# A change to a kernel

A Trainium2 kernel in raw Bass. Each change is traced through the code before it is run; then its result is given, and at the end why.

## The inputs

From the reference program:

~~~python
kernel_name = 'mk_flamingo_gated_d1_seqx_r2_b1d803'
~~~

The reference program's inputs, by name, type and shape:

~~~text
x: float32 [16, 512, 512]
ctx_1024: float32 [16, 512, 512]
mask_BxS2_if1: int32 [16, 512]
g_xattn: float32 [1]
g_ffn: float32 [1]
L0_xattn_Wq: float32 [512, 512]
L0_xattn_bq: float32 [512]
L0_xattn_Wk: float32 [512, 512]
L0_xattn_bk: float32 [512]
L0_xattn_Wv: float32 [512, 512]
L0_xattn_bv: float32 [512]
L0_xattn_Wo: float32 [512, 512]
L0_xattn_bo: float32 [512]
L0_ffn_W_r: float32 [512, 512]
L0_ffn_W_k: float32 [512, 512]
L0_ffn_W_v: float32 [512, 512]
L0_ffn_mu_r: float32 [512]
L0_ffn_mu_k: float32 [512]
~~~

## The kernel

This version passes the check below. Parts that the changes do not touch are left out, as marked.

~~~python
from contextlib import ExitStack
import numpy as np
import concourse.bass as bass
from concourse import mybir
ALU = mybir.AluOpType
ACT = mybir.ActivationFunctionType
F32 = mybir.dt.float32
F32R = mybir.dt.float32r
I32 = mybir.dt.int32
P = 128
HEADS = 16
LN_EPS = 1e-5
MASKED = -1e30
RSQRT_SEED = float(0x5F3759DF)
def wait(engine, semaphore, count):
    if not isinstance(count, int) or count > 0:
        engine.wait_ge(semaphore, count)
def stand_alone(engine, semaphore, b):
    if not isinstance(b, int):
        engine.sem_inc(semaphore, 1)
def exact_product(nc, out, stationary, moving, steps, first=True, last=True):
    for n in steps:
        (s_high, s_low), (m_high, m_low) = stationary(n), moving(n)
        nc.tensor.matmul(out, s_high, m_high, start=first and n == steps[0], stop=False)
        nc.tensor.matmul(out, s_high, m_low, start=False, stop=False)
        done = nc.tensor.matmul(out, s_low, m_high, start=False, stop=last and n == steps[-1])
    return done
def attention_phase(nc, x, ctxT, mask, g_xattn, wqT, bq, wkT, bk, wvT, bv, woT, bo, x1):
    B, S, D = x.shape
    H = HEADS
    DH = D // H
    SCALE = float(DH) ** -0.5
    T = S // P
    K = D // P
    HG = P // DH
    PARTS = P // DH
    assert T == 4 and K == 4 and HG == 4 and PARTS == 4
    SEG = [P * t * (t + 1) // 2 for t in range(T + 1)]
    PT_AT = {0: 0, 1: 512, 3: 896, 2: 1024}
    PT_SETS = [[0], [1, 3], [2]]
    PT_COLS = [(0, 512), (512, 1024), (1024, 1280)]
    with ExitStack() as ctx:
        def sb(name, shape, dt=F32):
            return ctx.enter_context(nc.sbuf_tensor(name, shape, dt))
        def psum(name):
            return ctx.enter_context(nc.psum_tensor(name, [P, 512], F32))
        def sem(name):
            return ctx.enter_context(nc.semaphore(name))
# ... lines 49 to 100 left out
        q_high, k_high = sem("q_high"), sem("k_high")
        q_low, k_low = sem("q_low"), sem("k_low")
        v_copied = sem("v_copied")
        q_stacked = [sem(f"q_stacked{n}") for n in range(2)]
        k_stacked = [sem(f"k_stacked{n}") for n in range(2)]
        mask_loaded = sem("mask_loaded")
        mask_ready = sem("mask_ready")
        bias_ready = sem("bias_ready")
        scores_done = sem("scores_done")
        scores_read = sem("scores_read")
        exp_done = sem("exp_done")
        pt_done = sem("pt_done")
        pt_act = sem("pt_act")
        pt_dve = sem("pt_dve")
        values_done = sem("values_done")
        inv_step = sem("inv_step")
        norm_spread = sem("norm_spread")
        norm_done = sem("norm_done")
        norm_copied = sem("norm_copied")
        normalised = sem("normalised")
        attn_high = sem("attn_high")
        attn_low = sem("attn_low")
        res_loaded = [sem(f"res_loaded{n}") for n in range(2)]
        res_ready = sem("res_ready")
        o_added = sem("o_added")
        x1_stored = [sem(f"x1_stored{n}") for n in range(2)]
        def room(tensor, n):
            flat = tensor[:].rearrange("p a b -> p (a b)")[:, K * D * n:K * D * (n + 1)]
            return flat.rearrange("p (k n) -> p k n", k=K)
        w_raw = {"q": room(probsT, 0), "k": room(probsT, 1), "v": room(probs, 0), "o": room(probsT, 0)}
        SETS = 3 * H
        TILES = T * H
        LN = 14
        STATS_ORDER = (2, 3, 0, 1)
        BANK = {"q": (1, 1, 1, 1), "k": (0, 0, 1, 0), "v": (1, 0, 1, 0), "o": (0, 0, 1, 0), "x": (1, 0, 1, 0)}
        def proj(kind, n):
            return proj_ps[BANK[kind][n]]
        block = ctx.enter_context(nc.Block())
        def x_tile(m):
            return tile_in[m] if m < 2 else x_io[m - 2]
        def stacked_count(b, g):
            return 64 * (K // 2) * b + 64 * (g // 2 + 1)
        @block.sync
        def _(sp):
            def peek_x(b, n):
                sp.wait_ge(c_low, K * b)
                stand_alone(sp, sp_turns, b)
                sp.dma_start(tile_in[n][:], x[b, P * (n + 2):P * (n + 3)]).then_inc(x_peeked[n], 16)
            def load_x(b, m):
                if m >= 2:
                    wait(sp, x1_stored[m % 2], 32 * (b - 1))
                    wait(sp, xt_done, T * b)
                elif not isinstance(b, int) or b > 0:
                    sp.wait_ge(bn_done, T * b + m + 1)
                stand_alone(sp, sp_turns, b)
                sp.dma_start(x_tile(m)[:], x[b, P * m:P * m + P]).then_inc(x_loaded[m], 16)
            def load_c(b, k):
                if k < 2:
                    sp.wait_ge(xt_done, T * b + k + 1)
                else:
                    sp.wait_ge(c_low, K * b + k - 1)
                stand_alone(sp, sp_turns, b)
                sp.dma_start(tile_in[k % 2][:], ctxT[b, P * k:P * k + P]).then_inc(c_loaded[k % 2], 16)
            def load_mask(b):
                wait(sp, bias_ready, 7 * b)
                stand_alone(sp, sp_turns, b)
                sp.dma_start(mask_row[:].bitcast(I32), mask[b].partition_broadcast(P)).then_inc(mask_loaded, 16)
            def stack(b, g, low_done, stacks, parts, stacked):
                sp.wait_ge(low_done, K * b + g + 1)
                stand_alone(sp, sp_turns, b)
                wait(sp, scores_done, SETS * b + 3 * HG * (g - 1))
                for p in range(PARTS):
                    sp.dma_start(stacks[g % 2][DH * p:DH * p + DH, :, :].bitcast(F32),
                                 staged[parts[p]][:].bitcast(F32)).then_inc(stacked[g % 2], 16)
            def stack_q(b, g):
                stack(b, g, q_low, q_stack, (0, 0, 1, 1), q_stacked)
            def stack_k(b, g):
                stack(b, g, k_low, k_stack, (0, 1, 0, 1), k_stacked)
            def load_residual(b, m, last):
                if m >= 2 or last:
                    sp.wait_ge(x1_stored[m % 2], 32 * b + (16 if m >= 2 else 0))
                else:
                    sp.wait_ge(xt_done, T * (b + 1) + m + 3)
                stand_alone(sp, sp_turns, b)
                sp.dma_start(x_io[m % 2][:], x[b, P * m:P * m + P]).then_inc(res_loaded[m % 2], 16)
            def store_x1(b, m):
                sp.wait_ge(o_added, T * b + m + 1)
                stand_alone(sp, sp_turns, b)
                sp.dma_start(x1[b, P * m:P * m + P], x_io[m % 2][:]).then_inc(x1_stored[m % 2], 16)
            def iteration(i, has_prev, has_next):
                if has_next:
                    peek_x(i + 1, 0)
                    peek_x(i + 1, 1)
                stack_k(i, 1)
                if has_prev:
                    load_residual(i - 1, 0, not has_next)
                    load_residual(i - 1, 1, not has_next)
                if has_next:
                    load_mask(i + 1)
                    load_x(i + 1, 0)
                    load_x(i + 1, 1)
                stack_q(i, 2)
                if has_prev:
                    store_x1(i - 1, 0)
                stack_k(i, 2)
                if has_prev:
                    load_residual(i - 1, 2, False)
                    store_x1(i - 1, 1)
                    load_residual(i - 1, 3, False)
                    store_x1(i - 1, 2)
                    store_x1(i - 1, 3)
                if has_next:
                    load_x(i + 1, 2)
                    load_x(i + 1, 3)
                stack_q(i, 3)
                if has_next:
                    load_c(i + 1, 0)
                stack_k(i, 3)
                if has_next:
                    load_c(i + 1, 1)
                    load_c(i + 1, 2)
                    load_c(i + 1, 3)
                    stack_q(i + 1, 0)
                    stack_k(i + 1, 0)
                    stack_q(i + 1, 1)
            for m in range(T):
                load_x(0, m)
            sp.dma_start(w_raw["q"], wqT).then_inc(w_loaded["q"], 16)
            for k in range(2):
                load_c(0, k)
            sp.dma_start(w_raw["k"], wkT).then_inc(w_loaded["k"], 16)
            for n, col in enumerate((bq, bk, bv)):
                sp.dma_start(columns[:, n, :], col).then_inc(small_loaded, 16)
            sp.dma_start(gate[:], g_xattn.partition_broadcast(P)).then_inc(small_loaded, 16)
            sp.dma_start(bo_gated[:], bo.partition_broadcast(P)).then_inc(small_loaded, 16)
            load_mask(0)
            sp.dma_start(w_raw["v"], wvT).then_inc(w_loaded["v"], 16)
            load_c(0, 2)
            load_c(0, 3)
            sp.wait_ge(w_low, 1)
            sp.dma_start(w_raw["o"], woT).then_inc(w_loaded["o"], 16)
            stack_q(0, 0)
            stack_k(0, 0)
            stack_q(0, 1)
            iteration(0, False, True)
            with sp.Fori(1, B - 1) as i:
                iteration(i, True, True)
            iteration(B - 1, True, False)
            for m in range(2):
                load_residual(B - 1, m, True)
            for m in range(T):
                store_x1(B - 1, m)
                if m < 2:
                    load_residual(B - 1, m + 2, True)
            for n in range(2):
                sp.wait_ge(x1_stored[n], 32 * B)
        @block.gpsimd
        def _(pool):
# ... lines 259 to 265 left out
            def mask_to_bias(b):
                pool.wait_ge(mask_loaded, 16 * (b + 1))
                stand_alone(pool, pool_turns, b)
                nc.gpsimd.tensor_scalar(mask_row[:], mask_row[:].bitcast(I32), 0, MASKED, ALU.is_equal,
                                        ALU.mult).then_inc(mask_ready, 1)
            def add_residual_bias(b, m):
                pool.wait_ge(res_loaded[m % 2], 16 * (T // 2 * b + m // 2 + 1))
                nc.gpsimd.tensor_tensor(x_io[m % 2][:], x_io[m % 2][:], bo_gated[:], ALU.add).then_inc(res_ready, 1)
# ... lines 274 to 295 left out
            def apply_layernorm(b, m):
                pool.wait_ge(x_loaded[m], 16 * (b + 1))
                stand_alone(pool, pool_turns, b)
                nc.gpsimd.tensor_scalar(x_tile(m)[:], x_tile(m)[:], moments[:, m, 0:1], newton[:, 1, m:m + 1],
                                        ALU.subtract, ALU.mult).then_inc(ln_applied, 1)
            def low_part_c(b, k):
                pool.wait_ge(c_high, K * b + k + 1)
                nc.gpsimd.tensor_tensor(cT[1][:, k, :], tile_in[k % 2][:], cT[0][:, k, :].bitcast(F32),
                                        ALU.subtract).then_inc(c_low, 1)
            def iteration(i, has_prev, has_next):
                if has_prev:
                    spread_inverse(i - 1, 3)
                    add_residual_bias(i - 1, 0)
                    add_residual_bias(i - 1, 1)
                if has_next:
                    mask_to_bias(i + 1)
                spread_inverse(i, 0)
                if has_next:
                    invert_deviation(i + 1)
                if has_prev:
                    add_residual_bias(i - 1, 2)
                if has_next:
                    apply_layernorm(i + 1, 0)
                if has_prev:
                    add_residual_bias(i - 1, 3)
                if has_next:
                    apply_layernorm(i + 1, 1)
                spread_inverse(i, 1)
                if has_next:
                    apply_layernorm(i + 1, 2)
                    apply_layernorm(i + 1, 3)
                    for k in range(K):
                        low_part_c(i + 1, k)
                spread_inverse(i, 2)
# ... lines 330 to 344 left out
            pool.wait_ge(pool_const, 5)
            iteration(0, False, True)
            with pool.Fori(1, B - 1) as i:
                iteration(i, True, True)
            iteration(B - 1, True, False)
            spread_inverse(B - 1, 3)
            for m in range(T):
                add_residual_bias(B - 1, m)
        @block.scalar
        def _(act):
            def high_part_x(b, m):
                act.wait_ge(xt_done, T * b + m + 1)
                wait(act, q_done, K * b)
                nc.scalar.copy(xT[0][:, :, P * m:P * m + P], proj("x", m)[:].rearrange("p (k n) -> p k n", k=K)
                               ).then_inc(xt_high, 1)
            def high_part_c(b, k):
                act.wait_ge(c_loaded[k % 2], 16 * (K // 2 * b + k // 2 + 1))
                wait(act, k_done, K * b)
                nc.scalar.copy(cT[0][:, k, :], tile_in[k % 2][:]).then_inc(c_high, 1)
            def high_part_q(b, g):
                act.wait_ge(q_done, K * b + g + 1)
                if g > 0:
                    act.wait_ge(k_stacked[(g - 1) % 2], stacked_count(b, g - 1))
                else:
                    wait(act, k_stacked[1], 64 * (K // 2) * b)
                nc.scalar.activation(staged[0][:], proj("q", g)[:], ACT.Identity, bias=columns[:, 0, g:g + 1]
                                     ).then_inc(q_high, 1)
            def high_part_k(b, g):
                act.wait_ge(k_done, K * b + g + 1)
                act.wait_ge(q_stacked[g % 2], stacked_count(b, g))
                nc.scalar.activation(staged[0][:], proj("k", g)[:], ACT.Identity, bias=columns[:, 1, g:g + 1]
                                     ).then_inc(k_high, 1)
            def copy_v(b, m):
                act.wait_ge(v_done, T * b + m + 1)
                wait(act, values_done, K * b)
                nc.scalar.copy(v[:, m, :], proj("v", m)[:]).then_inc(v_copied, 1)
            def copy_norm(b, t):
                act.wait_ge(norm_done, K * b + t + 1)
                nc.scalar.copy(norm[:], norm_ps[:]).then_inc(norm_copied, 1)
            def high_part_attn(b, t):
                act.wait_ge(normalised, K * b + t + 1)
                wait(act, o_done, T * b)
                nc.scalar.activation(attn[0][:, t, :], norm[:], ACT.Identity, bias=columns[:, 2, t:t + 1]
                                     ).then_inc(attn_high, 1)
            def transposed(b, h, n):
                act.wait_ge(pt_done, SETS * b + 3 * h + n + 1)
                wait(act, values_done, K * b + h // HG)
                lo, hi = PT_COLS[n]
                nc.scalar.copy(probsT[:, h % HG, lo:hi], pt_ps[n % 2][:, 0:hi - lo]).then_inc(pt_act, 1)
            def exponent(b, h, t):
                act.wait_ge(scores_read, TILES * b + T * h + t + 1)
                here = probs[:, h % 2, SEG[t]:SEG[t + 1]]
                at = (h // HG, t, h % HG)
                nc.scalar.activation(here, here, ACT.Exp, bias=least[:, at[0], at[1], at[2]:at[2] + 1], scale=-1.0,
                                     accum_out=sums[:, at[0], at[1], at[2]:at[2] + 1]).then_inc(exp_done, 1)
            def after(i, s, has_prev, has_next):
                if s == 0:
                    high_part_k(i, 1)
                if s == 1:
                    copy_v(i, 0)
                    if has_prev:
                        high_part_attn(i - 1, 3)
                    copy_v(i, 1)
                if s == 2:
                    copy_v(i, 2)
                    copy_v(i, 3)
                if s == 3:
                    high_part_q(i, 2)
                if s == 4:
                    high_part_k(i, 2)
                if s == 6:
                    high_part_attn(i, 0)
                if s == 7:
                    high_part_q(i, 3)
                if 8 <= s <= 11 and has_next:
                    high_part_x(i + 1, s - 8)
                if s == 8:
                    high_part_k(i, 3)
                if 9 <= s <= 12 and has_next:
                    high_part_c(i + 1, s - 9)
                if s == 10:
                    high_part_attn(i, 1)
                if s == 12 and has_next:
                    high_part_q(i + 1, 0)
                if s == 13 and has_next:
                    high_part_k(i + 1, 0)
                if s == 14:
                    high_part_attn(i, 2)
                    if has_next:
                        high_part_q(i + 1, 1)
            def iteration(i, has_prev, has_next):
                for s in range(H):
                    before = (i, s - 1) if s > 0 else (i - 1, H - 1)
                    exponent(i, s, 0)
                    exponent(i, s, 1)
                    if s > 0 or has_prev:
                        transposed(*before, 0)
                    if s % HG == 1 and (s > 1 or has_prev):
                        copy_norm(*((i, s // HG - 1) if s > 1 else (i - 1, K - 1)))
                    exponent(i, s, 2)
                    exponent(i, s, 3)
                    if s > 0 or has_prev:
                        transposed(*before, 2)
                    after(i, s, has_prev, has_next)
            def split_weights(n, name):
                act.wait_ge(w_loaded[name], 16)
                nc.scalar.copy(w[name][0][:], w_raw[name]).then_inc(w_high, 1)
# ... lines 452 to 459 left out
            act.wait_ge(small_loaded, 16 * 5)
            high_part_q(0, 0)
            high_part_k(0, 0)
            split_weights(2, "v")
            high_part_q(0, 1)
            nc.scalar.activation(gate[:], gate[:], ACT.Tanh).then_inc(gate_ready, 1)
            split_weights(3, "o")
            iteration(0, False, True)
            with act.Fori(1, B - 1) as i:
                iteration(i, True, True)
            iteration(B - 1, True, False)
            for n in (0, 2):
                transposed(B - 1, H - 1, n)
# ... lines 473 to 475 left out
        def _(dve):
            def layernorm_stats(b, n):
                m = STATS_ORDER[n]
                if m < 2 or isinstance(b, int) and b == 0:
                    dve.wait_ge(x_loaded[m], 16 * (b + 1))
                    tile = x_tile(m)
                else:
                    dve.wait_ge(x_peeked[m - 2], 16 * b)
                    tile = tile_in[m - 2]
# ... lines 485 to 492 left out
            def low_part_x(b, m):
                dve.wait_ge(xt_high, T * b + m + 1)
                nc.vector.tensor_tensor(xT[1][:, :, P * m:P * m + P], proj("x", m)[:].rearrange("p (k n) -> p k n", k=K),
                                        xT[0][:, :, P * m:P * m + P].bitcast(F32), ALU.subtract).then_inc(xt_low, 1)
            def low_part_q(b, g):
                dve.wait_ge(q_high, K * b + g + 1)
                nc.vector.scalar_tensor_tensor(out=staged[1][:], in0=proj("q", g)[:], scalar=columns[:, 0, g:g + 1],
                                               in1=staged[0][:].bitcast(F32), op0=ALU.add, op1=ALU.subtract
                                               ).then_inc(q_low, 1)
            def low_part_k(b, g):
                dve.wait_ge(k_high, K * b + g + 1)
                nc.vector.scalar_tensor_tensor(out=staged[1][:], in0=proj("k", g)[:], scalar=columns[:, 1, g:g + 1],
                                               in1=staged[0][:].bitcast(F32), op0=ALU.add, op1=ALU.subtract
                                               ).then_inc(k_low, 1)
            def build_bias(b, t):
                dve.wait_ge(mask_ready, b + 1)
# ... lines 509 to 513 left out
            def bias_scores(b, h, t):
# ... lines 515 to 521 left out
                if t != 1 or h == 0:
                    stand_alone(dve, dve_turns, b)
                at = P if t == 1 else 0
                width = P * (t + 1)
                nc.vector.tensor_tensor_reduce(
# ... lines 527 to 529 left out
            def transposed(b, h):
                dve.wait_ge(pt_done, SETS * b + 3 * h + 2)
                wait(dve, values_done, K * b + h // HG)
                lo, hi = PT_COLS[1]
                nc.vector.tensor_copy(probsT[:, h % HG, lo:hi], pt_ps[1][:, 0:hi - lo]).then_inc(pt_dve, 1)
            def invert_sums(b, t):
                dve.wait_ge(exp_done, TILES * b + T * HG * (t + 1))
                nc.vector.scalar_tensor_tensor(out=live[:], in0=least[:, t], scalar=-MASKED / 100, in1=sums[:, t],
                                               op0=ALU.is_lt, op1=ALU.mult).then_inc(inv_step, 1)
                dve.wait_ge(inv_step, 2 * (K * b + t) + 1)
                wait(dve, norm_spread, K * b + t)
                nc.vector.reciprocal(inverse[:], live[:]).then_inc(inv_step, 1)
            def normalise(b, t):
                dve.wait_ge(norm_copied, K * b + t + 1)
                dve.wait_ge(values_done, K * b + t + 1)
                nc.vector.tensor_tensor(norm[:], value_ps[:], norm[:], ALU.mult).then_inc(normalised, 1)
            def low_part_attn(b, t):
                dve.wait_ge(attn_high, K * b + t + 1)
                nc.vector.scalar_tensor_tensor(out=attn[1][:, t, :], in0=norm[:], scalar=columns[:, 2, t:t + 1],
                                               in1=attn[0][:, t, :].bitcast(F32), op0=ALU.add, op1=ALU.subtract
                                               ).then_inc(attn_low, 1)
            def add_output(b, m):
                dve.wait_ge(o_done, T * b + m + 1)
                dve.wait_ge(res_ready, T * b + m + 1)
                nc.vector.scalar_tensor_tensor(out=x_io[m % 2][:], in0=proj("o", m)[:], scalar=gate[:, 0:1],
                                               in1=x_io[m % 2][:], op0=ALU.mult, op1=ALU.add).then_inc(o_added, 1)
            def between(i, s, has_prev, has_next):
                if s == 0 and has_prev:
                    invert_sums(i - 1, 3)
                if s == 1:
                    low_part_k(i, 1)
                    if has_prev:
                        normalise(i - 1, 3)
                if s == 2 and has_prev:
                    low_part_attn(i - 1, 3)
                if s == 4:
                    low_part_q(i, 2)
                    if has_prev:
                        add_output(i - 1, 0)
                    invert_sums(i, 0)
                if s == 5:
                    low_part_k(i, 2)
                    if has_prev:
                        add_output(i - 1, 1)
                if s == 6:
                    normalise(i, 0)
                    if has_prev:
                        add_output(i - 1, 2)
                if s == 7:
                    low_part_attn(i, 0)
                    if has_prev:
                        add_output(i - 1, 3)
                if s == 8:
                    low_part_q(i, 3)
                    invert_sums(i, 1)
                if 9 <= s <= 12 and has_next:
                    low_part_x(i + 1, s - 9)
                if s == 9:
                    low_part_k(i, 3)
                if s == 10:
                    normalise(i, 1)
                if s == 11:
                    low_part_attn(i, 1)
                if s == 12:
                    invert_sums(i, 2)
                if s == 13 and has_next:
                    low_part_q(i + 1, 0)
                if s == 14:
                    normalise(i, 2)
                    if has_next:
                        low_part_k(i + 1, 0)
                if s == 15:
                    low_part_attn(i, 2)
                    if has_next:
                        low_part_q(i + 1, 1)
            def iteration(i, has_prev, has_next):
                for s in range(H):
                    rebuild = has_next and s == H - 1
                    for t in range(3):
                        bias_scores(i, s, t)
                        if rebuild and t > 0:
                            build_bias(i + 1, t - 1)
                    between(i, s, has_prev, has_next)
                    bias_scores(i, s, 3)
                    if rebuild:
                        build_bias(i + 1, 2)
                        build_bias(i + 1, 3)
                    if s > 0:
                        transposed(i, s - 1)
                    elif has_prev:
                        transposed(i - 1, H - 1)
                    if s < 4 and has_next:
                        layernorm_stats(i + 1, s)
                        if s == 3:
                            aggregate_stats(i + 1)
            def split_weights(n, name):
                dve.wait_ge(w_high, n + 1)
                nc.vector.tensor_tensor(w[name][1][:], w_raw[name], w[name][0][:].bitcast(F32),
                                        ALU.subtract).then_inc(w_low, 1)
# ... lines 629 to 634 left out
            split_weights(1, "k")
            low_part_q(0, 0)
            low_part_k(0, 0)
            split_weights(2, "v")
            low_part_q(0, 1)
            split_weights(3, "o")
            dve.wait_ge(w_low, 4)
            dve.wait_ge(pool_const, 5)
            for t in range(T):
                build_bias(0, t)
            iteration(0, False, True)
            with dve.Fori(1, B - 1) as i:
                iteration(i, True, True)
            iteration(B - 1, True, False)
            transposed(B - 1, H - 1)
            invert_sums(B - 1, 3)
            normalise(B - 1, 3)
            low_part_attn(B - 1, 3)
            for m in range(T):
                add_output(B - 1, m)
        @block.tensor
        def _(pe):
            def scores(b, h, c):
# ... lines 658 to 663 left out
                for t in ((0, 1), (2,), (3,))[c]:
                    at = P if t == 1 else 0
                    last = nc.tensor.matmul(bank[:, at:at + P * (t + 1)], q_stack[g % 2][:, j, P * t:P * t + P],
                                            k_stack[g % 2][:, j, 0:P * (t + 1)], start=True, stop=True)
                last.then_inc(scores_done, 1)
            def transpose_probs(b, h, n):
                if n == 0:
                    pe.wait_ge(exp_done, TILES * b + T * (h + 1))
                if n == 1:
                    wait(pe, pt_dve, H * b + h)
                else:
                    wait(pe, pt_act, 2 * (H * b + h) + n // 2)
                for k in PT_SETS[n]:
# ... lines 677 to 679 left out
                                                   probs[:, h % 2, SEG[t] + P * k:SEG[t] + P * k + P], ident[:])
                last.then_inc(pt_done, 1)
            def transpose_inverse(b, t):
                pe.wait_ge(norm_spread, K * b + t + 1)
                wait(pe, norm_copied, K * b + t)
                for n in range(T):
                    last = nc.tensor.transpose(norm_ps[:, P * n:P * n + P], norm[:, P * n:P * n + P], ident[:])
                last.then_inc(norm_done, 1)
            def values(b, t):
                pe.wait_ge(pt_act, 2 * H * b + 2 * HG * (t + 1))
                pe.wait_ge(pt_dve, H * b + HG * (t + 1))
                if t == 0:
                    pe.wait_ge(v_copied, T * (b + 1))
                wait(pe, normalised, K * b + t)
                for k in range(T):
                    for j in range(HG):
                        last = nc.tensor.matmul(value_ps[DH * j:DH * j + DH, P * k:S],
                                                v[:, k, P * t + DH * j:P * t + DH * j + DH],
                                                probsT[:, j, PT_AT[k]:PT_AT[k] + S - P * k],
                                                start=(k == 0), stop=(k == T - 1), skip_group_check=True)
                last.then_inc(values_done, 1)
            def product(kind, n, k, stationary, moving, done):
                last = exact_product(nc, proj(kind, n)[:], stationary, moving, [k], k == 0, k == K - 1)
                if k == K - 1:
                    last.then_inc(done, 1)
            def project_q(b, g, k, has_prev=True):
                if k == 0 and g == 0:
                    pe.wait_ge(xt_low, T * (b + 1))
                elif k == 0 and g == 1:
                    pe.wait_ge(q_low, K * b + 1)
                elif k == 0 and g == 2:
                    pe.wait_ge(v_copied, T * b + 3)
                elif k == 0 and has_prev:
                    pe.wait_ge(o_added, T * b - 1)
                elif k == 0:
                    pe.wait_ge(k_low, K * b + 3)
                product("q", g, k, lambda k: [part[:, k, P * g:P * g + P] for part in w["q"]],
                        lambda k: [part[:, k, :] for part in xT], q_done)
            def project_k(b, g, k, has_prev=True):
                if k == 0 and g == 0:
                    pe.wait_ge(c_low, K * (b + 1))
                    pe.wait_ge(xt_low, T * (b + 1))
                elif k == 0 and g == 1:
                    pe.wait_ge(k_low, K * b + 1)
                elif k == 0 and g == 2:
                    pe.wait_ge(q_low, K * b + 3)
                elif k == 0 and has_prev:
                    pe.wait_ge(o_added, T * b)
                elif k == 0:
                    pe.wait_ge(v_copied, T * (b + 1))
                product("k", g, k, lambda k: [part[:, k, P * g:P * g + P] for part in w["k"]],
                        lambda k: [part[:, k, :] for part in cT], k_done)
            def project_v(b, m, k):
                if k == 0 and m == 0:
                    pe.wait_ge(q_low, K * b + 2)
                elif k == 0 and m == 1:
                    pe.wait_ge(k_low, K * b + 2)
                elif k == 0:
                    pe.wait_ge(v_copied, T * b + m - 1)
                product("v", m, k, lambda k: [part[:, k, P * m:P * m + P] for part in cT],
                        lambda k: [part[:, k, :] for part in w["v"]], v_done)
            def project_o(b, m, k, has_next=True):
                if k == 0 and m == 0:
                    pe.wait_ge(attn_low, K * (b + 1))
                    if has_next:
                        pe.wait_ge(v_copied, T * (b + 2))
                    else:
                        pe.wait_ge(k_low, K * (b + 1))
                elif k == 0 and m == 2 and has_next:
                    pe.wait_ge(k_low, K * (b + 1) + 3)
                elif k == 0 and m == 2:
                    pe.wait_ge(q_low, K * (b + 1))
                elif k == 0:
                    pe.wait_ge(o_added, T * b + (1 if m == 1 else 2))
                product("o", m, k, lambda k: [part[:, k, P * m:P * m + P] for part in attn],
                        lambda k: [part[:, k, :] for part in w["o"]], o_done)
            def transpose_x(b, m):
                pe.wait_ge(ln_applied, T * b + m + 1)
                if m == 0:
                    wait(pe, q_low, K * b)
                elif m == 1:
                    wait(pe, k_low, K * b)
                else:
                    pe.wait_ge(xt_low, T * b + m - 1)
                for k in range(K):
                    last = nc.tensor.transpose(proj("x", m)[:, P * k:P * k + P], x_tile(m)[:, P * k:P * k + P], ident[:])
                last.then_inc(xt_done, 1)
            NOW = {0: "k1", 1: "v0 v1", 2: "v2 v3", 3: "q2", 4: "k2", 7: "q3", 8: "k3"}
            PREV = {3: "o0", 4: "o1", 5: "o2", 6: "o3"}
            NEXT = {12: "q0", 13: "k0", 14: "q1"}
            def project(i, s, has_prev, has_next, third):
                pieces = [(i, x) for x in NOW.get(s, "").split()]
                if has_prev:
                    pieces += [(i - 1, x) for x in PREV.get(s, "").split()]
                if has_next:
                    pieces += [(i + 1, x) for x in NEXT.get(s, "").split()]
                steps = [(b, x, k) for b, x in pieces for k in range(K)]
                a, z = len(steps) * third // 4, len(steps) * (third + 1) // 4
                for b, x, k in steps[a:z if third < 2 else None]:
                    n = int(x[1])
                    if x[0] == "q":
                        project_q(b, n, k, has_prev)
                    elif x[0] == "k":
                        project_k(b, n, k, has_prev)
                    elif x[0] == "v":
                        project_v(b, n, k)
                    else:
                        project_o(b, n, k)
            def iteration(i, has_prev, has_next):
                for s in range(H):
                    before = (i, s - 1) if s > 0 else (i - 1, H - 1)
                    scores(i, s, 0)
                    scores(i, s, 1)
                    project(i, s, has_prev, has_next, 0)
                    if s > 0 or has_prev:
                        transpose_probs(*before, 0)
                    project(i, s, has_prev, has_next, 1)
                    scores(i, s, 2)
                    if s > 0 or has_prev:
                        transpose_probs(*before, 1)
                    project(i, s, has_prev, has_next, 2)
                    if s > 0 or has_prev:
                        transpose_probs(*before, 2)
                    if 8 <= s <= 11 and has_next:
                        transpose_x(i + 1, s - 8)
                    if s % HG == 0 and (s > 0 or has_prev):
                        group = (i, s // HG - 1) if s > 0 else (i - 1, K - 1)
                        values(*group)
                        transpose_inverse(*group)
            pe.wait_ge(pool_const, 4)
            for m in range(T):
                transpose_x(0, m)
            pe.wait_ge(w_low, 1)
            for k in range(K):
                project_q(0, 0, k)
            pe.wait_ge(w_low, 2)
            for k in range(K):
                project_k(0, 0, k)
            for k in range(K):
                project_q(0, 1, k)
            pe.wait_ge(w_low, 3)
            iteration(0, False, True)
            with pe.Fori(1, B - 1) as i:
                iteration(i, True, True)
            iteration(B - 1, True, False)
            for n in range(3):
                transpose_probs(B - 1, H - 1, n)
            values(B - 1, K - 1)
            transpose_inverse(B - 1, K - 1)
            for m in range(T):
                for k in range(K):
                    project_o(B - 1, m, k, False)
def channel_mix_phase(nc, x1, g_ffn, wrT, wkT, wvT, mu_r, mu_k, out):
    B, S, D = x1.shape
    T = S // P
    K = D // P
    with ExitStack() as ctx:
        def sb(name, shape, dt=F32):
            return ctx.enter_context(nc.sbuf_tensor(name, shape, dt))
        def psums(name, n):
            return [ctx.enter_context(nc.psum_tensor(f"{name}{i}", [P, 512], F32)) for i in range(n)]
        def sem(name):
            return ctx.enter_context(nc.semaphore(name))
        def pair(name):
            return [sb(f"{name}_{part}", [P, K, S], F32R) for part in ("high", "low")]
        w = {n: pair(f"ffn_w{n}") for n in "krv"}
        w_raw = {"k": sb("ffn_raw_k", [P, K, D]), "r": sb("ffn_raw_r", [P, K, D])}
        w_raw["v"] = w_raw["k"]
        x_in = sb("ffn_x_in", [P, T, D])
        xT = sb("ffn_xT", [P, K, S + 1])
        delta = sb("delta", [P, K, S])
        mixed = {n: sb(f"mixed_{n}", [P, 2, S]) for n in "kr"}
        mix = {n: pair(f"mix_{n}") for n in "kr"}
        relu = sb("relu", [P, 2, S])
# ... lines 854 to 888 left out
        LN = T + T + 10
        block = ctx.enter_context(nc.Block())
        @block.sync
        def _(sp):
            def load_x(b):
                wait(sp, xt_done, T * b)
                stand_alone(sp, sp_turns, b)
                sp.dma_start(x_in[:], x1[b].rearrange("(t p) d -> p t d", p=P)).then_inc(x_loaded, 16)
            def load_res(b, m):
                wait(sp, stored[m], 16 * b)
                stand_alone(sp, sp_turns, b)
                sp.dma_start(res[:, m, :], x1[b, P * m:P * m + P]).then_inc(res_loaded[m], 16)
            def store(b, m):
                sp.wait_ge(added, T * b + m + 1)
                stand_alone(sp, sp_turns, b)
                sp.dma_start(out[b, P * m:P * m + P], res[:, m, :]).then_inc(stored[m], 16)
            def iteration(i, has_next):
                for m in range(T):
                    load_res(i, m)
                if has_next:
                    load_x(i + 1)
                for m in range(T):
                    store(i, m)
            load_x(0)
            sp.dma_start(w_raw["k"][:], wkT).then_inc(w_loaded["k"], 16)
            sp.dma_start(w_raw["r"][:], wrT).then_inc(w_loaded["r"], 16)
# ... lines 915 to 920 left out
            with sp.Fori(1, B - 1) as i:
                iteration(i, True)
            iteration(B - 1, False)
            for m in range(T):
                sp.wait_ge(stored[m], 16 * B)
        @block.gpsimd
        def _(pool):
            def apply_layernorm(b, m):
                pool.wait_ge(ln_stats, b + 1)
                stand_alone(pool, pool_turns, b)
                nc.gpsimd.tensor_scalar(x_in[:, m, :], x_in[:, m, :], moments[:, m, 0:1], rstd[:, m:m + 1],
                                        ALU.subtract, ALU.mult).then_inc(ln_applied, 1)
            def take_delta(b, k):
                pool.wait_ge(xt_copied, T * (b + 1))
                nc.gpsimd.tensor_tensor(delta[:, k, :], xT[:, k, 1:S + 1], xT[:, k, 0:S], ALU.subtract).then_inc(delta_done, 1)
            def low_part_act(b, k):
                pool.wait_ge(kact_high, K * b + k + 1)
                nc.gpsimd.tensor_tensor(kact[1][:, k, :], square[:, k % 2, :], kact[0][:, k, :].bitcast(F32),
                                        ALU.subtract).then_inc(kact_low, 1)
            def iteration(i, has_next):
                if has_next:
                    apply_layernorm(i + 1, 0)
                low_part_act(i, 0)
                if has_next:
                    apply_layernorm(i + 1, 1)
                low_part_act(i, 1)
                if has_next:
                    apply_layernorm(i + 1, 2)
                low_part_act(i, 2)
                if has_next:
                    apply_layernorm(i + 1, 3)
                low_part_act(i, 3)
                if has_next:
                    for k in range(K):
                        take_delta(i + 1, k)
# ... lines 956 to 965 left out
            with pool.Fori(1, B - 1) as i:
                iteration(i, True)
            iteration(B - 1, False)
        @block.scalar
        def _(act):
# ... lines 971 to 975 left out
            def high_part_mix(b, n, k, done):
                act.wait_ge(mixed_done[n], K * b + k + 1)
                wait(act, done, K * b)
                nc.scalar.copy(mix[n][0][:, k, :], mixed[n][:, k % 2, :]).then_inc(mix_high[n], 1)
            def relu_k(b, k):
                act.wait_ge(k_done, K * b + k + 1)
                wait(act, square_done, K * b + k - 1)
                nc.scalar.activation(relu[:, k % 2, :], k_ps[k % 2][:], ACT.Relu).then_inc(relu_done, 1)
            def high_part_act(b, k):
                act.wait_ge(square_done, K * b + k + 1)
                wait(act, v_done, T * b)
                nc.scalar.copy(kact[0][:, k, :], square[:, k % 2, :]).then_inc(kact_high, 1)
            def gate_r(b, m):
                act.wait_ge(r_done, T * b + m + 1)
                wait(act, y_done, T * (b - 1) + m + 1)
                nc.scalar.activation(r_tanh[:, m, :], r_ps[m % 2][:], ACT.Tanh, scale=0.5).then_inc(r_ready, 1)
            def iteration(i, has_next):
                relu_k(i, 0)
                for k in range(1, K):
                    relu_k(i, k)
                    high_part_act(i, k - 1)
                high_part_act(i, K - 1)
                for m in range(T):
                    if has_next:
                        copy_x(i + 1, m)
                for m in range(T):
                    gate_r(i, m)
                    if has_next:
                        high_part_mix(i + 1, "k", m, k_done)
                if has_next:
                    for k in range(K):
                        high_part_mix(i + 1, "r", k, r_done)
# ... lines 1008 to 1018 left out
            with act.Fori(1, B - 1) as i:
                iteration(i, True)
            iteration(B - 1, False)
        @block.vector
        def _(dve):
            def layernorm_stats(b):
# ... lines 1025 to 1042 left out
                for n in range(3):
# ... lines 1044 to 1047 left out
                    dve.wait_ge(ln_step, at + 4 + 3 * n)
                    step = nc.vector.scalar_tensor_tensor(out=rstd[:] if n == 2 else guess, in0=power, scalar=1.5,
                                                          in1=guess, op0=ALU.add, op1=ALU.mult)
                    if n < 2:
                        step.then_inc(ln_step, 1)
                        dve.wait_ge(ln_step, at + 5 + 3 * n)
                    else:
                        step.then_inc(ln_stats, 1)
            def mix_tokens(b, n, k):
# ... lines 1057 to 1061 left out
            def low_part_mix(b, n, k):
                dve.wait_ge(mix_high[n], K * b + k + 1)
                nc.vector.tensor_tensor(mix[n][1][:, k, :], mixed[n][:, k % 2, :], mix[n][0][:, k, :].bitcast(F32),
                                        ALU.subtract).then_inc(mix_low[n], 1)
# ... lines 1066 to 1080 left out
            def iteration(i, has_next):
                if has_next:
                    layernorm_stats(i + 1)
                for k in range(K):
                    square_k(i, k)
                if has_next:
                    mix_tokens(i + 1, "k", 0)
                    for k in range(1, K):
                        mix_tokens(i + 1, "k", k)
                        low_part_mix(i + 1, "k", k - 1)
                    low_part_mix(i + 1, "k", K - 1)
                    mix_tokens(i + 1, "r", 0)
                    for k in range(1, K):
                        mix_tokens(i + 1, "r", k)
                        low_part_mix(i + 1, "r", k - 1)
                        combine(i, k - 1)
                    low_part_mix(i + 1, "r", K - 1)
                    combine(i, K - 1)
                else:
                    for m in range(T):
                        combine(i, m)
# ... lines 1102 to 1117 left out
            with dve.Fori(1, B - 1) as i:
                iteration(i, True)
            iteration(B - 1, False)
        @block.tensor
        def _(pe):
            def transpose_x(b, m):
                pe.wait_ge(ln_applied, T * b + m + 1)
                wait(pe, xt_copied, T * b + m - 1)
                for k in range(K):
                    last = nc.tensor.transpose(x_ps[m % 2][:, P * k:P * k + P], x_in[:, m, P * k:P * k + P], ident[:])
                last.then_inc(xt_done, 1)
            def project_k(b, g):
                if g == 0:
                    pe.wait_ge(mix_low["k"], K * (b + 1))
                wait(pe, square_done, K * b + g - 1)
                exact_product(nc, k_ps[g % 2][:], lambda k: [part[:, k, P * g:P * g + P] for part in w["k"]],
                              lambda k: [part[:, k, :] for part in mix["k"]], range(K)).then_inc(k_done, 1)
# ... lines 1135 to 1140 left out
            def project_v(b, m):
                if m == 0:
                    pe.wait_ge(kact_low, K * (b + 1))
                wait(pe, y_done, T * b + m - 1)
                exact_product(nc, v_ps[m % 2][:], lambda k: [part[:, k, P * m:P * m + P] for part in kact],
                              lambda k: [part[:, k, :] for part in w["v"]], range(K)).then_inc(v_done, 1)
            def iteration(i, has_next):
                for g in range(K):
                    project_k(i, g)
                if has_next:
                    for m in range(T):
                        transpose_x(i + 1, m)
                for m in range(T):
                    project_r(i, m)
                for m in range(T):
                    project_v(i, m)
# ... lines 1157 to 1161 left out
            with pe.Fori(1, B - 1) as i:
                iteration(i, True)
            iteration(B - 1, False)
def build(nc, x, ctxT, mask, g_xattn, g_ffn, wqT, bq, wkT, bk, wvT, bv, woT, bo, w_rT, w_kT, w_vT, mu_r, mu_k, out):
    x1 = nc.dram_tensor("x1", list(x.shape), F32, kind="Internal").ap()
    attention_phase(nc, x, ctxT, mask, g_xattn, wqT, bq, wkT, bk, wvT, bv, woT, bo, x1)
    channel_mix_phase(nc, x1, g_ffn, w_rT, w_kT, w_vT, mu_r, mu_k, out)
def lay_out(inputs):
    a = {n: np.asarray(v) for n, v in inputs.items()}
    D = a["x"].shape[-1]
    K, DH = D // P, D // HEADS
    def tiles(w):
        return np.ascontiguousarray(w.T.reshape(K, P, -1).transpose(1, 0, 2))
    def head_interleaved(v):
        return v.reshape(K, P // DH, DH, -1).swapaxes(1, 2).reshape(D, -1)
    def columns(v):
        return np.ascontiguousarray(v.reshape(K, P).T)
# ... lines 1179 to 1198 left out
def kernel(**inputs):
    import concourse.bacc as bacc
    from concourse.bass_utils import run_bass_kernel_spmd
    arrays = lay_out(inputs)
    nc = bacc.Bacc("TRN2", target_bir_lowering=False, num_devices=1)
    args = {n: nc.dram_tensor(f"in_{n}", v.shape, mybir.dt.from_np(v.dtype), kind="ExternalInput").ap()
            for n, v in arrays.items()}
    out = nc.dram_tensor("out_x", arrays["x"].shape, F32, kind="ExternalOutput").ap()
# ... lines 1207 to 1210 left out
~~~

## The check

Each version is built for the chip and then run in the instruction-level simulator with its race detector on. The run must end, and the outputs must be finite and agree with the reference within bounds. A version can fail by a data race, a semaphore race, a deadlock, NaN or inf, wrong values, a read of memory that it has not written, or a refusal by the build. The simulator fills memory that was never written with NaN and refuses most reads of bytes that still belong to an earlier tile.

## Change 1, to the kernel above

~~~diff
--- before.py
+++ after.py
@@ -132,7 +132,7 @@
         TILES = T * H
         LN = 14
         STATS_ORDER = (2, 3, 0, 1)
-        BANK = {"q": (1, 1, 1, 1), "k": (0, 0, 1, 0), "v": (1, 0, 1, 0), "o": (0, 0, 1, 0), "x": (1, 0, 1, 0)}
+        BANK = {"v": (0, 1, 0, 1), "q": (0, 0, 0, 1), "o": (1, 1, 0, 0), "k": (1, 1, 0, 1), "x": (0, 1, 0, 1)}
         def proj(kind, n):
             return proj_ps[BANK[kind][n]]
         block = ctx.enter_context(nc.Block())
@@ -202,18 +202,19 @@
                 stack_q(i, 2)
                 if has_prev:
                     store_x1(i - 1, 0)
+                    load_residual(i - 1, 2, False)
                 stack_k(i, 2)
                 if has_prev:
-                    load_residual(i - 1, 2, False)
                     store_x1(i - 1, 1)
                     load_residual(i - 1, 3, False)
                     store_x1(i - 1, 2)
+                stack_q(i, 3)
+                if has_next:
+                    load_x(i + 1, 2)
+                if has_prev:
                     store_x1(i - 1, 3)
                 if has_next:
-                    load_x(i + 1, 2)
                     load_x(i + 1, 3)
-                stack_q(i, 3)
-                if has_next:
                     load_c(i + 1, 0)
                 stack_k(i, 3)
                 if has_next:
@@ -400,22 +401,21 @@
             def after(i, s, has_prev, has_next):
                 if s == 0:
                     high_part_k(i, 1)
+                    copy_v(i, 0)
                 if s == 1:
-                    copy_v(i, 0)
+                    copy_v(i, 1)
                     if has_prev:
                         high_part_attn(i - 1, 3)
-                    copy_v(i, 1)
+                    copy_v(i, 2)
                 if s == 2:
-                    copy_v(i, 2)
                     copy_v(i, 3)
-                if s == 3:
                     high_part_q(i, 2)
                 if s == 4:
                     high_part_k(i, 2)
                 if s == 6:
+                    high_part_q(i, 3)
+                if s == 7:
                     high_part_attn(i, 0)
-                if s == 7:
-                    high_part_q(i, 3)
                 if 8 <= s <= 11 and has_next:
                     high_part_x(i + 1, s - 8)
                 if s == 8:
@@ -562,25 +562,26 @@
                         normalise(i - 1, 3)
                 if s == 2 and has_prev:
                     low_part_attn(i - 1, 3)
+                if s == 3:
+                    low_part_q(i, 2)
                 if s == 4:
-                    low_part_q(i, 2)
                     if has_prev:
                         add_output(i - 1, 0)
                     invert_sums(i, 0)
                 if s == 5:
                     low_part_k(i, 2)
-                    if has_prev:
-                        add_output(i - 1, 1)
                 if s == 6:
                     normalise(i, 0)
                     if has_prev:
+                        add_output(i - 1, 1)
+                if s == 7:
+                    low_part_q(i, 3)
+                    if has_prev:
                         add_output(i - 1, 2)
-                if s == 7:
-                    low_part_attn(i, 0)
+                if s == 8:
                     if has_prev:
                         add_output(i - 1, 3)
-                if s == 8:
-                    low_part_q(i, 3)
+                    low_part_attn(i, 0)
                     invert_sums(i, 1)
                 if 9 <= s <= 12 and has_next:
                     low_part_x(i + 1, s - 9)
@@ -710,23 +711,19 @@
                 elif k == 0 and g == 2:
                     pe.wait_ge(v_copied, T * b + 3)
                 elif k == 0 and has_prev:
-                    pe.wait_ge(o_added, T * b - 1)
+                    pe.wait_ge(o_added, T * (b - 1) + 2)
                 elif k == 0:
-                    pe.wait_ge(k_low, K * b + 3)
+                    pe.wait_ge(v_copied, T * (b + 1))
                 product("q", g, k, lambda k: [part[:, k, P * g:P * g + P] for part in w["q"]],
                         lambda k: [part[:, k, :] for part in xT], q_done)
-            def project_k(b, g, k, has_prev=True):
+            def project_k(b, g, k):
                 if k == 0 and g == 0:
                     pe.wait_ge(c_low, K * (b + 1))
                     pe.wait_ge(xt_low, T * (b + 1))
                 elif k == 0 and g == 1:
                     pe.wait_ge(k_low, K * b + 1)
-                elif k == 0 and g == 2:
-                    pe.wait_ge(q_low, K * b + 3)
-                elif k == 0 and has_prev:
-                    pe.wait_ge(o_added, T * b)
                 elif k == 0:
-                    pe.wait_ge(v_copied, T * (b + 1))
+                    pe.wait_ge(q_low, K * b + g + 1)
                 product("k", g, k, lambda k: [part[:, k, P * g:P * g + P] for part in w["k"]],
                         lambda k: [part[:, k, :] for part in cT], k_done)
             def project_v(b, m, k):
@@ -748,15 +745,16 @@
                 elif k == 0 and m == 2 and has_next:
                     pe.wait_ge(k_low, K * (b + 1) + 3)
                 elif k == 0 and m == 2:
-                    pe.wait_ge(q_low, K * (b + 1))
+                    pe.wait_ge(o_added, T * b)
                 elif k == 0:
-                    pe.wait_ge(o_added, T * b + (1 if m == 1 else 2))
+                    pe.wait_ge(o_added, T * b + m)
                 product("o", m, k, lambda k: [part[:, k, P * m:P * m + P] for part in attn],
                         lambda k: [part[:, k, :] for part in w["o"]], o_done)
             def transpose_x(b, m):
                 pe.wait_ge(ln_applied, T * b + m + 1)
                 if m == 0:
-                    wait(pe, q_low, K * b)
+                    wait(pe, k_low, K * b - 1)
+                    wait(pe, o_added, T * (b - 1))
                 elif m == 1:
                     wait(pe, k_low, K * b)
                 else:
@@ -764,13 +762,12 @@
                 for k in range(K):
                     last = nc.tensor.transpose(proj("x", m)[:, P * k:P * k + P], x_tile(m)[:, P * k:P * k + P], ident[:])
                 last.then_inc(xt_done, 1)
-            NOW = {0: "k1", 1: "v0 v1", 2: "v2 v3", 3: "q2", 4: "k2", 7: "q3", 8: "k3"}
-            PREV = {3: "o0", 4: "o1", 5: "o2", 6: "o3"}
-            NEXT = {12: "q0", 13: "k0", 14: "q1"}
+            NOW = {0: "v0", 1: "v1 v2", 2: "v3 q2", 4: "k2", 6: "q3", 8: "k3"}
+            PREV = {3: "o0", 5: "o1", 6: "o2", 7: "o3"}
+            NEXT = {12: "q0", 13: "k0", 14: "q1", 15: "k1"}
             def project(i, s, has_prev, has_next, third):
-                pieces = [(i, x) for x in NOW.get(s, "").split()]
-                if has_prev:
-                    pieces += [(i - 1, x) for x in PREV.get(s, "").split()]
+                pieces = [(i - 1, x) for x in PREV.get(s, "").split()] if has_prev else []
+                pieces += [(i, x) for x in NOW.get(s, "").split()]
                 if has_next:
                     pieces += [(i + 1, x) for x in NEXT.get(s, "").split()]
                 steps = [(b, x, k) for b, x in pieces for k in range(K)]
@@ -780,7 +777,7 @@
                     if x[0] == "q":
                         project_q(b, n, k, has_prev)
                     elif x[0] == "k":
-                        project_k(b, n, k, has_prev)
+                        project_k(b, n, k)
                     elif x[0] == "v":
                         project_v(b, n, k)
                     else:
@@ -817,6 +814,8 @@
                 project_k(0, 0, k)
             for k in range(K):
                 project_q(0, 1, k)
+            for k in range(K):
+                project_k(0, 1, k)
             pe.wait_ge(w_low, 3)
             iteration(0, False, True)
             with pe.Fori(1, B - 1) as i:
~~~

### Trace

1. The diff, in order.
 - BANK: remaps `proj_ps` banks for all of v, q, o, k and x.
 - SP: `load_residual(i-1,2)` goes ahead of `stack_k(i,2)`. `stack_q(i,3)` and `load_x(i+1,2)` go ahead of `store_x1(i-1,3)`. These touch x_io, staged, x1_stored and res_loaded.
 - ACT `after`: copy_v moves to s0/s1/s1/s2, high_part_q(2) to s2, high_part_q(3) to s6, high_part_attn(0) to s7.
 - DVE `between`: low_part_q(2) moves to s3, add_output 1/2/3 to s6/s7/s8, low_part_q(3) to s7, low_part_attn(0) to s8.
 - - PE: new waits in project_q g3, project_k g3, project_o, and transpose_x m0; new NOW/PREV/NEXT tables; PREV pieces issue first; k1 joins the prologue.

2. PE order in a middle trip i.
 - s0 v0; s1 v1 v2; s2 v3 q2; s3 o0; s4 k2; s5 o1; s6 o2 q3; s7 o3; s8 k3 then x0; s9 x1; s10 x2; s11 x3; s12 q0; s13 k0; s14 q1; s15 k1.
 - The o pieces belong to i-1; x, and q and k from s12 on, belong to i+1.
 - Bank 0: v0, v2, q2, k2, o2, o3, x0, x2, q0, q1.
 - Bank 1: v1, v3, o0, o1, q3, k3, x1, x3, k0, k1.
 - `project` runs its steps in list order, so groups in one bank never interleave, and each begins with `start=first`.

3. Does every writer of bank 0 wait for the last reader of the earlier content?
 - v0: q_low K*b+2 covers q1. v2: v_copied T*b+1 covers v0. q2: v_copied T*b+3 covers v2.
 - k2: `q_low, K * b + g + 1` with g=2 covers q2. o2: k_low K*(b+1)+3 covers k2 of i.
 - o3: `o_added, T * b + m` with m=3 covers o2.
 - x0 with b=i+1: `wait(pe, o_added, T * (b - 1))` = 4i covers o3 of i-1.
 - x2: xt_low T*b+1 covers x0. q0: xt_low T*(b+1) covers x2. q1: q_low K*b+1 covers q0.
 Bank 0 is closed for middle trips.

4. The same for bank 1.
 - v1: k_low K*b+2 covers k1. v3: v_copied T*b+2 covers v1. o0: `v_copied, T * (b + 2)` = 4(i+1) covers v3.
 - o1: o_added T*b+1 covers o0. q3: `o_added, T * (b - 1) + 2` covers o1 of i-1.
 - k3: q_low K*b+4 covers q3. x1: k_low K*b covers k3. x3: xt_low T*b+2 covers x1. k0: xt_low T*(b+1) covers x3. k1: k_low K*b+1 covers k0.
 Every reader is named. Each second DVE reader also follows ACT through q_high, k_high or xt_high, so the two engines do not meet in one bank. The Trainium skill's PSUM page treats even two simultaneous reads as a collision, which this ordering prevents.

5. Edge trips.
 - i=0 has no o. q3 follows v3 in bank 1 and waits v_copied T*(0+1)=4, which covers it. x0 for b=1 follows k2: k_low K*1-1=3, and the o_added count 0 is skipped.
 - Prologue x0: counts -1 and -4 are skipped by `count > 0`. k1 in the prologue waits k_low 1; w k is ready by the earlier `w_low, 2`, and cT through k0's c_low 4.
 - Last trip, b=B-1: final o0 waits k_low K*B, so k3 in bank 1 has been read. o2 in bank 0 follows o3 of B-2, covered by `o_added, T * b`. o1 waits T*b+1 and o3 T*b+3.
 - First Fori trip i=1: q3 waits 2, x0 with b=2 waits 4 on o_added; both are exact.

6. Is there a cycle around s0 and s1? ACT at s0 now has copy_v(i,0), waiting values_done K*i.
 - PE reaches values(i-1,3) at the end of s0; it needs transposed(i-1,15) on ACT, which precedes `after`, and on DVE at s0's end.
 - v0 on PE needs q_low from DVE s15. high_part_k(i,1) finds k_done from s15, and q_stacked[1] from SP's stack_q at the end of its trip.
 - v2 sits in the third part of s1 (steps 4..8) and waits for that copy_v(0). ACT's copy_v(1) needs v1, which waits for DVE low_part_k(1) at s1. DVE's normalise there needs copy_norm, which is mid-s1 on ACT, before `after`. No edge returns.

7. s2 to s5.
 - high_part_q(2) at ACT s2 needs q2 (PE s2, v_copied 3 from ACT s1) and k_stacked[1] from stack_k(i,1), fed by DVE s1.
 - low_part_q(2) at DVE s3 follows it. o0 at PE s3 needs attn_low from DVE s2 and v3's copy from ACT s2. add_output(0) is at DVE s4; o1 at s5 needs it.
 - k2 at s4 and high_part_k(2) at ACT s4 need stack_q(i,2), which waits for scores of heads 0..3, finished in s3. DVE s5 then has low_part_k(2).

8. s6 to s8, the tightest place.
 - q3 on PE s6 waits for add_output(1) in DVE s6. That step needs score sets 0 and 1 of s6, issued before `project`, plus o1 from s5.
 - ACT s6 high_part_q(3) needs q3 and k_stacked[0] count 64*2b+128; stack_k(i,2) depends on DVE s5.
 - DVE s7 runs low_part_q(3), then add_output(2). o3 on PE s7 waits for the latter. ACT s7 high_part_attn(0) waits o_done T*i, which is o3.
 - DVE s8: add_output(3), low_part_attn(0), invert_sums(1). x0 at PE s8 follows add_output(3). All edges point forward.

9. SP and Pool against step 8.
 - store_x1(0) needs DVE s4; load_residual(2) waits x1_stored[0] at 32b+16. Pool can then add residual 2 for DVE s7.
 - store_x1(1) needs DVE s6; load_residual(3) follows before `stack_q(i, 3)`, so Pool's residual 3 serves DVE s8.
 - Pool's apply_layernorm(i+1,0) lies ahead of residual 3 and needs only x0, loaded earlier.
 - stack_q(3) waits q_low 4 from DVE s7 and heads 0..7 from PE s7.
 - Is x_io[0] overwritten too soon by load_x(i+1,2)? Its wait is x1_stored[0] >= 32i, met only when stores 0 and 2 of i-1 have fully landed. load_x(3) waits the same on x1_stored[1], after store 3.

10. Buffers touched by moved work.
 - staged keeps the order q0 k0 q1 k1 q2 k2 q3 k3; each high part waits on the previous stack's semaphore.
 - xT is rewritten after `wait(act, q_done, K * b)`, cT after k_done; v products precede k3 on the in-order PE.
 - norm is rewritten by spread_inverse, whose body is left out. On DVE, low_part_attn(0) still precedes invert_sums(1), as printed, so the printed order toward it is kept.
 - The bodies of scores and bias_scores are likewise unseen; their calls are unchanged. No operand or shape changes, so no new legality question arises.

11. Weighing. No uncovered bank reuse, cycle or early overwrite appears in the printed lines. The riskiest new access is x0's transpose into bank 0 after o3, closed by `wait(pe, o_added, T * (b - 1))`; q3 after o1 is next, closed by `T * (b - 1) + 2`. The remaining doubt lies in the unseen spread_inverse waits. The forecast is a pass.

Verdict before the run: it passes the check (chance of passing: 90 in 100).

### Result

The version passed the check.

## Why change 1 passed

A near version deadlocked:

~~~text
DeadlockException: Deadlock detected!
simulate(): machine quiescent with 14 timeline(s) still parked — deadlock:
  Core 0: ACT waits for PE, PE waits for DVE, DVE waits for ACT.
  The program has branches, so an instruction said to be still to come may never run.
  Core 0: ACT is stuck at I-1307 (Activation, kernel.py:388): o_done (Sem132) is 3 and must be >= 4. PE I-3948 (Matmult, kernel.py:26) adds 1 on each pass of its loop, and PE is stuck in that loop at I-4151; 11 more instructions would add to it.
[cut]
~~~

From that version to this one:

~~~diff
--- before.py
+++ after.py
@@ -414,6 +414,7 @@
                     high_part_k(i, 2)
                 if s == 6:
+                    high_part_q(i, 3)
+                if s == 7:
                     high_part_attn(i, 0)
-                    high_part_q(i, 3)
                 if 8 <= s <= 11 and has_next:
                     high_part_x(i + 1, s - 8)
@@ -576,5 +577,4 @@
                 if s == 7:
                     low_part_q(i, 3)
-                    low_part_attn(i, 0)
                     if has_prev:
                         add_output(i - 1, 2)
@@ -582,4 +582,5 @@
                     if has_prev:
                         add_output(i - 1, 3)
+                    low_part_attn(i, 0)
                     invert_sums(i, 1)
                 if 9 <= s <= 12 and has_next:
~~~

The weakest place is s6 to s8 of a looped trip, where the in-order queues of ACT, PE and DVE feed one another. `high_part_attn(i, 0)` waits `o_done, T * b`, met only by o3 of i-1. PE's o3 waits `o_added, T * b + m` with m=3, met by `add_output(i - 1, 2)`. On DVE that call stands behind `low_part_q(i, 3)`, which needs `high_part_q(i, 3)` from ACT.

The version is sound because ACT issues `high_part_q(i, 3)` at s6, ahead of `high_part_attn(i, 0)` at s7, and DVE issues `low_part_attn(i, 0)` at s8, behind `add_output(i - 1, 2)`.

The near version reversed both. `high_part_attn(i, 0)` stood ahead of `high_part_q(i, 3)`, and `low_part_attn(i, 0)` ahead of `add_output(i - 1, 2)`. Either reversal alone closes a loop, by the code; neither was run alone. The message fits: ACT I-1307 has o_done 3 and must have 4, and ACT waits for PE, PE for DVE, DVE for ACT. PE is likely at o3 and DVE likely at `low_part_q(i, 3)`; the printed part names neither wait. The deciding rule comes from the code: an instruction must not stand ahead, on an in-order queue, of one its own wait depends on. The Trainium skill's PSUM page gives strict FIFO for ScalarE and VectorE.

On a chip. No chip run of this version is shown, and a pass in the simulator leaves that open.

The trace in hindsight. One link in step 7 is false: k2 on PE waits only for `q_low`, and it is `high_part_k(i, 2)` that needs `stack_q(i, 2)`; the forward order still holds. Step 10's "No operand" is loose, since BANK moves PSUM operands to the other bank, of the same shape. Step 8 decided it: it followed q3 to `add_output(1)`, `low_part_q(3)` before `add_output(2)`, o3 after that, and `high_part_attn(0)` after o3, the last three being edges of the near version's loop. Recounted and correct: q3's wait of 2 at i=1, x0's wait of 4 at b=2, `stack_q(3)`'s 24 score sets within a trip, x1_stored 32i. Step 9's "needs only x0" covers the printed wait; `newton` likely comes from `invert_deviation`, whose body is left out. Step 10 rested on the unseen bodies of `spread_inverse`, `scores` and `bias_scores`. The pass settles those doubts for the simulator only.

To carry over. When work is moved between stages of a software pipeline on in-order engines, follow each moved wait to its producer and check that nothing ahead of that producer, on its own queue, needs what now stands behind the wait. Here that meant the ACT, PE and DVE order around o3 and q3.
